# A change to a kernel

A Trainium2 kernel in raw Bass. Each change is traced through the code before it is run; then its result is given, and at the end why.

## The kernel

This version passes the check below. Parts that the changes do not touch are left out, as marked.

~~~python
import itertools
from contextlib import ExitStack
import concourse.bass as bass
from concourse import mybir
ALU = mybir.AluOpType
ACT = mybir.ActivationFunctionType
AX = mybir.AxisListType
F32 = mybir.dt.float32
BF16 = mybir.dt.bfloat16
I32 = mybir.dt.int32
U8 = mybir.dt.uint8
F16 = mybir.dt.float16
U32 = mybir.dt.uint32
P = 128
WIN = 32
S = P // WIN
LN_EPS = 1e-5
BIG = 1e30
LN_SCALE = 1024.0
TOP_SCALE = 2.0 ** 14
# ... lines 21 to 30 stand in the diff
)
LEAD_PLAN = (
    [("gram_q", 0, "next"), ("norms_q", 2, "next"), ("gram_o", 0, "next"), ("norms_o", 2, "next"), ("xT0", 1, "next"), ("xT1", 3, "next"), ("ctxT", 6, "next"), ("KV", 7, "next"), ("Q0", 1, "next")]
    + [("Q1", 3, "next"), ("vnorm", 4, "next")]
)
BANK = {item: bank for item, bank, _ in PLAN + LEAD_PLAN}
def flamingo_block(nc, x, ctx_rows, mask, g_attn, g_ffn, wq, wk, wv, wo, gate_w, gate_r, gate_b, w1, b1, w2, b2, out):
    TOK, DM = x.shape
    NBATCH, KEYS, _ = ctx_rows.shape
    NQ = TOK // NBATCH
    U = 2 * NQ
    DUOS = TOK // (2 * U)
    NB = NBATCH // DUOS
    KC = DM // P
    NG, DH, HG = 8, 16, 4
    J = NG // S
    HP = HG // 2
    HALF = P // J
    OC = S * DH + S
    NE = 3
# ... lines 51 to 57 left out
    def in_turn(turn, bank, before=None):
        n = 0
        for item, b, kind in (LEAD_PLAN if turn.kind == "lead" else PLAN):
# ... lines 61 to 77 left out
    def ring_parts(D):
        at, n = 2 * U * D % RING, 2 * U
        first = min(n, RING - at)
        return [(slice(at, at + first), slice(0, first))] + ([(slice(0, n - first), slice(first, n))] if first < n else [])
    ACT_TILES, ROW_TILES = 3, 4
    RING = ACT_TILES * P
    class Turn:
        def __init__(self, kind, D, second=False, general=False):
# ... lines 86 to 88 left out
        def before(self, item, bank=None):
            bank = BANK[item] if item else bank
            at = in_turn(self, bank, item) if item else 0
            for D in range(-1, self.D):
                at += in_turn(turn_of(D), bank)
            return at
    def turn_of(D, general=False):
        kind = {-1: "lead", 0: "first", DUOS - 1: "last", DUOS: "tail"}.get(D, "mid")
        return Turn(kind, D, second=D == 1, general=general)
    def all_turns(body, general=False):
        for D in range(-1, DUOS + 1):
# ... lines 100 to 106 left out
    with ExitStack() as stack:
        def sb(name, shape, dt=F32):
            return stack.enter_context(nc.sbuf_tensor(name, shape, dt))
        def sem(name):
            return stack.enter_context(nc.semaphore(name))
        bank = [stack.enter_context(nc.psum_tensor(f"bank{i}", [P, 512], F32)) for i in range(8)]
# ... lines 113 to 121 left out
        b2_sb = sb("b2_sb", [P, NE, DM])
        gw_sb = sb("gw_sb", [P, KC * NE])
        gw_split = sb("gw_split", [P, 2, KC * NE], F16)
# ... lines 125 to 131 stand in the diff
        un_q = sb("un_q", [P, 2])
# ... lines 133 to 140 left out
        ident = sb("ident", [P, P])
# ... lines 142 to 173 left out
        x_sb = sb("x_sb", [U, 2, DM])
# ... lines 175 to 182 stand in the diff
        PT = sb("PT", [P, NB, HP * J, U])
        O_sb = sb("O_sb", [U, NB, HP * J, OC])
# ... lines 185 to 191 stand in the diff
        on_root = sb("on_root", [P, 1])
        on_scale = sb("on_scale", [P, 1])
        un_on = sb("un_on", [P, 1])
        OT = sb("OT", [P, 2, 2, HG, 2, NQ], F16)
        xr = sb("xr", [U, 2, DM])
        x1 = sb("x1", [U, 2, DM])
        ln2_st = sb("ln2_st", [U, 2, 6])
# ... lines 199 to 207 stand in the diff
        silu_u = sb("silu_u", [P, 2, 2, 2 * U])
# ... lines 209 to 232 left out
        bank_full = [sem(f"bank_full{i}") for i in range(8)]
# ... lines 234 to 249 left out
        w_hi = sem("w_hi")
# ... lines 251 to 257 stand in the diff
        b2_loaded = sem("b2_loaded")
# ... lines 259 to 280 left out
        xn_ready = sem("xn_ready")
# ... lines 282 to 287 left out
        v_taken = sem("v_taken")
# ... lines 289 to 299 left out
        h_ready = sem("h_ready")
        h_summed = sem("h_summed")
# ... lines 302 to 328 left out
        def full(eng, turn, item):
            eng.wait_ge(bank_full[BANK[item]], turn.before(item) + 1)
            return bank_free[BANK[item]]
        def taken(eng, turn, item):
            eng.wait_ge(bank_free[BANK[item]], turn.before(item) + 1)
# ... lines 334 to 345 left out
        def carried(eng):
            eng.sem_inc(waits_carried, 1)
# ... lines 348 to 355 left out
        def _(sp):
            sp.dma_start(x_sb[:], x_v[0]).then_inc(x_loaded, 16)
# ... lines 358 to 373 left out
            def load_context(N):
                for b in range(NB):
                    sp.dma_start(ctx_sb[WIN * b:WIN * (b + 1), :], ctx_v[N, b, bass.ds(start, WIN), :]).then_inc(ctx_loaded, 16)
            def body(turn, ahead=True):
                D = turn.D
                if turn.this:
                    if turn.kind != "first":
                        sp.wait_ge(ln2_stats, 2 * D)
# ... lines 382 to 396 stand in the diff
                    if turn.this:
                        sp.wait_ge(bank_full[BANK["O1"]], turn.before("O1") + 1)
                        carried(sp)
# ... lines 400 to 404 left out
                if turn.kind == "lead":
                    sp.wait_ge(consts_ready, 1)
                    spread_context_values()
                    sp.dma_start(b2_sb[:].rearrange("p e d -> p (e d)"), b2.broadcast_to([P, NE * DM])).then_inc(b2_loaded, 16)
                if turn.this:
                    def window(n, first_key, last):
                        sp.wait_ge(g_pe, n * G_PE + 1)
                        carried(sp)
                        for b in range(NB):
                            sp.dma_start(g_ctx[WIN * b:WIN * (b + 1), :],
                                         ctx_v[D, b, bass.ds(first_key, WIN), :]).then_inc(g_loaded, 16)
# ... lines 416 to 421 stand in the diff
                    for k, p, u, r in pieces_of(D - 1):
                        sp.dma_start(tile_coefs[p, k % ROW_TILES, :], coefs[r, u, :]).then_inc(coefs_moved, 16)
                if turn.third:
# ... lines 425 to 432 left out
                        sp.dma_start(tile_rows[p, k % ROW_TILES, :], x1[r, u, :]).then_inc(rows_moved, 16)
# ... lines 434 to 439 stand in the diff
                    sp.wait_ge(y_ready, k + 1)
                    sp.dma_start(out_v[k], tile_rows[:, k % ROW_TILES, :]).then_inc(y_stored, 16)
# ... lines 442 to 448 stand in the diff
            with sp.If(one_window > 0):
                for D in range(-1, DUOS + 1):
                    body(turn_of(D), ahead=D < DUOS - 2)
# ... lines 452 to 456 left out
        def _(pool):
            steps = [0]
            g = nc.gpsimd
            def norm_one(N, lead=False):
                pool.wait_ge(ln1_mean, 2 * N + 2)
                g.tensor_tensor(ln1_r[:, 0, :], ln1_mv[:, :, 1], eps_col[:], ALU.add)
                g.tensor_tensor(ln1_r[:, 3, :], ln1_mv[:, :, 0], minus_one[:], ALU.mult).then_inc(ln1_step, 1)
                pool.wait_ge(ln1_step, 3 * N + 1)
                g.tensor_tensor(ln1_r[:, 1, :], ln1_r[:, 0, :], minus_half[0:U, 0:2], ALU.pow).then_inc(ln1_step, 1)
                pool.wait_ge(ln1_step, 3 * N + 2)
# ... lines 467 to 469 left out
                pool.wait_ge(ln1_step, 3 * N + 3)
# ... lines 471 to 484 left out
            for half in range(2):
                rows = slice(HALF * half, HALF * (half + 1))
# ... lines 487 to 595 left out
        def _(sca):
# ... lines 597 to 599 left out
            def square_sum(col, src):
# ... lines 601 to 603 left out
                a.activation(b1_junk[:, 0:n], src, ACT.Square, accum_out=sq[:, col:col + 1]).then_inc(norms_summed, 1)
                squared[0] += 1
            def round_weights(c0, c1, n):
                sca.wait_ge(scales_ready, n)
                for c in range(c0, c1):
                    if c >= AHEAD:
                        sca.wait_ge(w_lo, c - AHEAD + 1)
                    a.activation(w_split[:, c, 0, :], w_slots[:, c + AHEAD, :], ACT.Copy,
                                 scale=scale_of(c)).then_inc(w_hi, 1)
# ... lines 613 to 618 left out
            a.activation(rows_junk, mask_sb[0:NQ, :], ACT.Copy, accum_out=row_count[:]).then_inc(rows_counted, 1)
# ... lines 620 to 622 left out
            def body(turn, opening=False):
                D = turn.D
                def exps(i):
                    taken(sca, turn, f"S{i}")
                    b = i // J * J
                    at = pair_scores(probs[:, b:b + 2], i)
                    a.activation(at, at, ACT.Exp).then_inc(probs_ready, 1)
# ... lines 630 to 638 left out
                def round_act(i, src, D=D):
                    e, half = divmod(i, 2)
                    for at, part in ring_parts(D - 1):
                        last = a.activation(act[:, 0, e, 2 * half:2 * half + 2, at], src[:, :, part], ACT.Copy,
                                            scale=scale[:, N_ACT + e:N_ACT + e + 1])
                    last.then_inc(act_hi, 1)
                def round_silu(D=D):
                    for i in (4, 5):
                        sca.wait_ge(acted, 2 * (D - 1) + i - 3)
                        round_act(i, silu_u[:, i % 2], D)
# ... lines 649 to 663 stand in the diff
                                 ACT.Copy).then_inc(free, 1)
                def normalise(N):
                    sca.wait_ge(ln1_rstd, N + 1)
                    for u in range(2):
                        a.activation(xn[:, u, :], x_sb[:, u, :], ACT.Identity, bias=ln1_r[:, 3, u:u + 1],
                                     scale=ln1_r[:, 2, u:u + 1]).then_inc(xn_ready, 1)
                def turned_context():
                    free = full(sca, turn, "ctxT")
                    a.activation(ctxT_sb[:].rearrange("p k n -> p (k n)"), bank[BANK["ctxT"]][:], ACT.Copy).then_inc(free, 1)
                def queries(i):
                    free = full(sca, turn, f"Q{i}")
                    a.activation(QT[:, :, 2 * i:2 * i + 2, :].rearrange("p b c q -> p c b q"),
                                 bank[BANK[f"Q{i}"]][:, 0:4 * U].rearrange("p (c b q) -> p c b q", c=2, b=NB),
                                 ACT.Copy, scale=un_q[:, 0:1]).then_inc(free, 1)
                def count_rows(N):
                    for u in range(2):
                        sca.wait_ge(h_ready, 2 * N + u + 1)
                        a.activation(h_abs[:, u, :], h[:, u, :], ACT.Abs, accum_out=h_sum[:, u:u + 1]).then_inc(h_summed, 1)
                def gate_exps():
# ... lines 683 to 700 left out
                if turn.kind == "lead":
# ... lines 702 to 710 left out
                    a.activation(b1_half[:], b1_sb[:, 2, :], ACT.Copy, scale=0.5).then_inc(gains_ready, 1)
                    for e in range(NE):
# ... lines 713 to 723 stand in the diff
                if turn.kind == "first":
# ... lines 725 to 764 left out
                if turn.this:
                    def window(n, first_key, last):
                        sca.wait_ge(g_pe, n * G_PE + 2)
                        a.activation(g_ctxT[:].rearrange("p k n -> p (k n)"), G_BANK[0][:], ACT.Copy).then_inc(g_act, 1)
# ... lines 769 to 772 left out
                    def after():
                        sca.wait_ge(g_divided, 2 * (D + 1))
                        a.activation(g_junk, g_On, ACT.Square, accum_out=g_sq[:]).then_inc(g_squared, 1)
# ... lines 776 to 780 left out
                if turn.prev:
                    up(3, ACT.Gelu, b1_sb[:, 1, :], un_up[:, 1:2]).then_inc(bank_free[BANK["up3"]], 1)
                    for i in (2, 3):
                        taken(sca, turn, f"up{i}")
                        round_act(i, act_t[:, i])
# ... lines 786 to 792 stand in the diff
                    gate_exps()
                if turn.second:
# ... lines 795 to 808 left out
                if turn.kind == "first":
                    round_weights(W1, W1 + AHEAD, 3)
                if turn.this:
                    for u in range(2):
# ... lines 813 to 818 stand in the diff
                        queries(1)
                    if turn.kind != "first":
                        count_rows(D)
            body(Turn("lead", -1), opening=True)
# ... lines 823 to 831 left out
        def _(dve):
# ... lines 833 to 854 left out
            def split_weights(c0, c1):
                for c in range(c0, c1):
                    dve.wait_ge(w_hi, c + 1)
                    v.scalar_tensor_tensor(w_split[:, c, 1, :], w_slots[:, c + AHEAD, :], scale_of(c),
                                           w_split[:, c, 0, :], ALU.mult, ALU.subtract).then_inc(w_lo, 1)
# ... lines 860 to 866 stand in the diff
            lead = Turn("lead", -1)
# ... lines 868 to 881 left out
            first, last, none = verdict[:, 0:1], verdict[:, 1:2], verdict[:, 2:3]
# ... lines 883 to 898 left out
            free = full(dve, lead, "norms_q")
            v.tensor_scalar(sq_all[:, N_Q:N_O], bank[BANK["norms_q"]][:, 0:2], TINY, None, ALU.max).then_inc(free, 1)
# ... lines 901 to 903 left out
            v.tensor_scalar(un_q[:, 0:1], unscale[:, N_Q:N_Q + 1], DH ** -0.5 / LN_SCALE, None, ALU.mult)
            v.tensor_scalar(un_q[:, 1:2], unscale[:, N_Q + 1:N_Q + 2], 1.0 / LN_SCALE, None, ALU.mult).then_inc(scales_ready, 1)
            split_weights(WQ, WQ + 2)
# ... lines 907 to 915 stand in the diff
            dve.wait_ge(verdict_ready, 1)
# ... lines 917 to 938 left out
            def body(turn):
                D = turn.D
                def scores(i):
                    src = bank[BANK[f"S{i}"]][0:U, :].rearrange("p (t k) -> p t k", k=WIN)
                    free = full(dve, turn, f"S{i}")
                    v.tensor_reduce(top[:, i, :], src, AX.X, ALU.max).then_inc(top_ready, 1)
                    dve.wait_ge(top_ready, NB * D + i + 1)
                    b = i // J * J
                    v.tensor_tensor(pair_scores(probs[:, b:b + 2], i).rearrange("p t (s k) -> p t s k", k=WIN),
                                    src.rearrange("p (t s) k -> p t s k", s=S),
                                    top[:, i, :].rearrange("p (t s) -> p t s", s=S).unsqueeze(3)
                                    .broadcast_to([U, 2 * HP, S, WIN]), ALU.subtract).then_inc(free, 1)
# ... lines 951 to 956 left out
                def down(i, turn=turn):
                    e, u = divmod(i, 2)
                    if u >= len(turn.tiles):
                        return
                    free = full(dve, turn, f"dn{i}")
                    slot = turn.tiles[u] % ROW_TILES
                    row = tile_rows[:, slot, :]
                    added = row
                    if e:
                        taken(dve, turn, f"dn{i - 2}")
                    else:
                        dve.wait_ge(coefs_moved, 16 * pieces_before(turn.D))
                        dve.wait_ge(rows_moved, 16 * pieces_before(turn.D))
                        if turn.kind == "tail":
                            if u == 0:
                                dve.wait_ge(rows_added, 1)
                            else:
                                bias_rows(u)
                            added = b2_sum[:, u, :]
                    ended = turn.kind == "tail" and e == NE - 1
                    v.scalar_tensor_tensor(row, bank[BANK[f"dn{i}"]][:], tile_coefs[:, slot, NE + e:NE + e + 1],
                                           added, ALU.mult, ALU.add).then_inc(y_ready if ended else free, 1)
# ... lines 979 to 986 left out
                def combine():
                    if D > 1:
                        dve.wait_ge(coefs_moved, 16 * pieces_before(D - 1))
                    free = full(dve, turn, "rank")
# ... lines 991 to 996 left out
                def next_keys():
                    free = full(dve, turn, "KV")
                    dve.wait_ge(v_taken, D + 2)
                    v.tensor_tensor(KB[:], bank[BANK["KV"]][:, 0:P].rearrange("p (b k) -> p b k", b=NB).unsqueeze(2)
                                    .broadcast_to([P, NB, S, WIN]),
                                    own_sel[:].unsqueeze(1).unsqueeze(3).broadcast_to([P, NB, S, WIN]),
                                    ALU.mult).then_inc(free, 1)
# ... lines 1004 to 1013 left out
                def add_attention(u):
                    free = full(dve, turn, f"W{u}")
                    v.scalar_tensor_tensor(x1[:, u, :], bank[BANK[f"W{u}"]][0:U, :], un_on[0:U, 0:1], xr[:, u, :],
                                           ALU.mult, ALU.add).then_inc(free, 1)
# ... lines 1018 to 1027 left out
                def next_stats(N):
                    dve.wait_ge(x_loaded, 16 * (N + 1))
                    for u in range(2):
                        norm_stats(u, x_sb, ln1_st, ln1_mv, ln1_stats, ln1_mean, 2 * N + u + 1)
                def value_norm():
                    free = full(dve, turn, "vnorm")
                    if turn.this:
                        dve.wait_ge(on_normed, D + 1)
                    v.tensor_copy(v_norm[:], bank[BANK["vnorm"]][:, 0:1]).then_inc(free, 1)
                def attention_norm():
                    dve.wait_ge(bank_free[BANK["vnorm"]], turn.before(None, BANK["vnorm"]))
# ... lines 1039 to 1049 left out
                def split_output(rows=range(2)):
                    for u in rows:
                        free = full(dve, turn, f"O{u}")
# ... lines 1053 to 1058 left out
                        last.then_inc(free, 1)
                def upper_norms():
                    free = full(dve, turn, "norms_up")
# ... lines 1062 to 1064 left out
                    v.scalar_tensor_tensor(sq_all[:, N_ACT:N_W2], src[:, NE:2 * NE], 2.0, sq_all[:, N_ACT:N_W2],
                                           ALU.mult, ALU.add).then_inc(free, 1)
# ... lines 1067 to 1069 left out
                def upper_scales():
                    scales(2, N_W1, N_W2)
# ... lines 1072 to 1084 stand in the diff
                    ins.then_inc(gate_step, 1)
                    dve.wait_ge(gate_step, GATE_STEPS * (D - 1) + gate_steps[0])
                if turn.kind == "lead":
                    nstep(v.tensor_scalar(gw_split[:, 0, :], gw_sb[:], scale[:, N_Q + 1:N_Q + 2], None, ALU.mult))
                    v.scalar_tensor_tensor(gw_split[:, 1, :], gw_sb[:], scale[:, N_Q + 1:N_Q + 2], gw_split[:, 0, :],
                                           ALU.mult, ALU.subtract).then_inc(gate_weights, 1)
# ... lines 1091 to 1093 left out
                    free = full(dve, turn, "norms_o")
                    v.tensor_scalar(sq_all[:, N_O:N_W1], bank[BANK["norms_o"]][:, 0:1], TINY, None, ALU.max).then_inc(free, 1)
# ... lines 1096 to 1100 left out
                    value_norm()
                if turn.kind == "first":
# ... lines 1103 to 1119 stand in the diff
                    invert_sums(1)
                if turn.kind == "first":
# ... lines 1122 to 1135 left out
                if turn.prev:
                    free = full(dve, turn, "gate")
# ... lines 1138 to 1146 left out
                    v.scalar_tensor_tensor(sc[:], parts[:, :, 0, :], un_q[0:U, 1:2],
                                           sc[:], ALU.mult, ALU.add).then_inc(free, 1)
# ... lines 1149 to 1151 left out
                    v.tensor_tensor(sc[:], sc[:], gt[:, 3, :].unsqueeze(2).broadcast_to([U, 2, NE]),
                                    ALU.subtract).then_inc(logits_ready, 1)
# ... lines 1154 to 1229 left out
                if turn.kind == "first":
                    if turn.general:
                        attention_scale()
                    split_output((0,))
# ... lines 1234 to 1244 stand in the diff
                if turn.third:
                    free = full(dve, turn, "late")
                    taken(dve, turn_of(1), "dn2")
                    v.scalar_tensor_tensor(tile_rows[:, 0, :], bank[BANK["late"]][:], tile_coefs[:, 0, 2 * NE - 1:2 * NE],
                                           tile_rows[:, 0, :], ALU.mult, ALU.add).then_inc(free, 1)
# ... lines 1250 to 1289 left out
                if turn.this and turn.kind != "first" and not turn.second:
                    split_output()
                if turn.prev and not turn.second:
                    split_act(4, silu_u[:, 0])
# ... lines 1294 to 1300 stand in the diff
                        dve.wait_ge(rows_moved, 16 * pieces_before(D))
                    add_attention(0)
                    if turn.second:
                        gate_up(4)
                    add_attention(1)
# ... lines 1306 to 1320 stand in the diff
                                    ALU.max).then_inc(free, 1)
                    taken(dve, turn, "norms_down")
# ... lines 1323 to 1334 left out
        def _(pe):
# ... lines 1336 to 1352 left out
            def transposes(dst, src, rows):
                for k in range(KC):
                    last = t.transpose(dst[:, k * rows:(k + 1) * rows], src[:, k * P:(k + 1) * P], ident[0:rows, 0:rows])
                return last
# ... lines 1357 to 1391 left out
            def probs_item(dst, b):
                for i in range(HP * J):
                    at = (i % J * HP + i // J) * U
# ... lines 1395 to 1402 left out
            def turned_output_item(dst, b):
                at = b % 2 * HG * NQ
# ... lines 1405 to 1416 left out
            def body(turn, opening=False):
                D = turn.D
                def item(name, turn=turn):
                    at = turn.before(name)
                    if not (isinstance(at, int) and at == 0):
                        pe.wait_ge(bank_free[BANK[name]], at)
                    return bank[BANK[name]]
                def done(name, ins):
                    ins.then_inc(bank_full[BANK[name]], 1)
# ... lines 1426 to 1429 left out
                def do_probs(b):
# ... lines 1431 to 1433 left out
                    else:
                        pe.wait_ge(probs_scaled, NB * D + b - 1 + 2 * (turn.kind == "first"))
# ... lines 1436 to 1443 left out
                def do_up(i):
# ... lines 1445 to 1448 left out
                    for m in range(2):
# ... lines 1450 to 1456 stand in the diff
                    e, u = divmod(i, 2)
                    if u >= len(turn.tiles):
                        return
                    at = turn.tiles[u] % ACT_TILES * P
                    dst = item(f"dn{i}", turn)
                    if u == 0:
                        pe.wait_ge(w_lo, W2 + (e + 1) * KC)
                        pe.wait_ge(act_ready, 6 * (D - 1) + 2 * e + 2)
                    done(f"dn{i}", down_chain(dst, e, at))
# ... lines 1466 to 1473 left out
                def do_rank():
                    dst = item("rank")
                    pe.wait_ge(ranks_ready, D)
                    done("rank", t.matmul(dst[0:U, 0:4 * NE], first_sel[:].rearrange("p a q -> p (a q)"),
                                          rank_hot[:].rearrange("p u r e -> p (u r e)"), start=True, stop=True))
# ... lines 1479 to 1491 stand in the diff
                    dst = item(name)
                    for e in range(n):
                        last = gram(dst[:, e * P:(e + 1) * P], c0 + e * KC, KC)
                    done(name, last)
# ... lines 1496 to 1499 left out
                def do_value_norm():
                    dst = item("vnorm")
                    pe.wait_ge(v_taken, D + 2)
                    done("vnorm", t.matmul(dst[:, 0:1], ones[:], v_sq[:], start=True, stop=True))
                def turn_x():
                    for u in range(2):
# ... lines 1506 to 1516 stand in the diff
                    done("ctxT", transposes(dst, ctx_sb, P))
                def do_keys_values():
                    dst = item("KV")
# ... lines 1520 to 1536 left out
                if turn.kind == "lead":
# ... lines 1538 to 1547 left out
                    pe.wait_ge(gate_weights, 1)
# ... lines 1549 to 1563 stand in the diff
                    do_scores(2)
                if turn.kind == "first":
# ... lines 1566 to 1568 left out
                if turn.next:
# ... lines 1570 to 1586 stand in the diff
                if turn.prev:
                    do_up(0)
                    do_up(1)
                if turn.kind == "first":
                    pe.wait_ge(bank_free[4], turn.before(None, 4))
# ... lines 1592 to 1602 left out
                if turn.this:
                    do_output(0)
                    do_output(1)
                    def window(n, first_key, last):
# ... lines 1607 to 1613 left out
                        for b in range(NB):
                            score_item(G_BANK[3], b).then_inc(g_pe, 1)
                            pe.wait_ge(g_act, n * G_ACT + 1 + 2 * b + 2)
                            probs_item(G_BANK[0], b).then_inc(g_pe, 1)
# ... lines 1618 to 1624 stand in the diff
                            window(D * (WINDOWS + 1) + c, c * WIN, False)
# ... lines 1626 to 1628 left out
                        for u in range(2):
                            for b in range(2):
                                for hp in range(HP):
                                    at = (b * HP + hp) * U
# ... lines 1633 to 1639 left out
                        carried(pe)
                if turn.kind == "first":
# ... lines 1642 to 1648 stand in the diff
                if turn.prev:
                    if turn.kind == "tail":
# ... lines 1651 to 1666 stand in the diff
                        dst = item(f"W{u}")
                        taken(pe, turn, f"O{u}")
# ... lines 1669 to 1675 left out
                        else:
                            done(f"W{u}", split_chain(dst[0:U, :], pairs))
                if turn.second:
# ... lines 1679 to 1684 stand in the diff
                        do_down(5)
                if turn.kind == "first":
# ... lines 1687 to 1697 left out
def kernel(**inputs):
# ... lines 1699 to 1704 left out
    B, NQ, DM = x.shape
    NG, HG, DH = 8, 4, 16
    KC = DM // P
    def rows(a):
# ... lines 1709 to 1734 left out
~~~

## The check

Each version is built for the chip and then run in the instruction-level simulator with its race detector on. The run must end, and the outputs must be finite and agree with the reference within bounds. A version can fail by a data race, a semaphore race, a deadlock, NaN or inf, wrong values, a read of memory that it has not written, or a refusal by the build. The simulator fills memory that was never written with NaN and refuses most reads of bytes that still belong to an earlier tile.

## Change 1, to the kernel above

~~~diff
--- before.py
+++ after.py
@@ -21,10 +21,10 @@
 EXPONENT = 0x7F800000
 TINY = 1e-30
 PLAN = (
-    [("ctxT", 6, "next"), ("S0", 0, "this"), ("S1", 1, "this"), ("hT0", 4, "prev"), ("hT1", 5, "prev")]
+    [("ctxT", 6, "next"), ("S0", 0, "this"), ("S1", 1, "this")]
     + [("S2", 2, "this"), ("S3", 3, "this"), ("gram_up", 5, "prep"), ("KV", 7, "next"), ("norms_up", 5, "prep"), ("gate", 6, "prev"), ("up0", 4, "prev"), ("up1", 5, "prev")]
     + [("PT0", 0, "this"), ("PT1", 1, "this"), ("up2", 4, "prev"), ("PT2", 2, "this"), ("PT3", 3, "this"), ("up3", 5, "prev")]
-    + [("O0", 0, "this"), ("O1", 2, "this"), ("xT0", 1, "next"), ("xT1", 3, "next"), ("vnorm", 4, "next"), ("late", 7, "third")]
+    + [("O0", 0, "this"), ("O1", 2, "this"), ("vnorm", 4, "next"), ("late", 7, "third")]
     + [("gram_down", 6, "prep"), ("up4", 6, "prev"), ("up5", 7, "prev"), ("Q0", 1, "next"), ("Q1", 3, "next")]
     + [("dn0", 5, "prev"), ("rank", 4, "prev"), ("dn1", 1, "prev"), ("dn2", 3, "prev"), ("dn3", 6, "prev")]
     + [("W0", 0, "this"), ("W1", 2, "this"), ("dn4", 5, "prev"), ("dn5", 7, "prev"), ("norms_down", 7, "prep")]
@@ -125,7 +125,6 @@
         N_Q, N_O, N_W1, N_ACT, N_W2, NORMS = 0, 2, 3, 3 + NE, 3 + 2 * NE, 3 + 3 * NE
         sq = sb("sq", [P, NORMS])
         sq_all = sb("sq_all", [P, NORMS])
-        gram_junk = sb("gram_junk", [P, NE, P], BF16)
         root = sb("root", [P, NORMS])
         scale = sb("scale", [P, NORMS])
         unscale = sb("unscale", [P, NORMS])
@@ -175,8 +174,9 @@
         ln1_st = sb("ln1_st", [U, 2, 6])
         ln1_mv = sb("ln1_mv", [U, 2, 2])
         ln1_r = sb("ln1_r", [U, 4, 2])
-        xn = sb("xn", [U, 2, DM])
-        xnT = sb("xnT", [P, 2, KC, 2, U], F16)
+        xn = x_sb
+        x16 = sb("x16", [U, 2, 2, DM], F16)
+        xnT = sb("xnT", [P, 2, 2, KC, U], F16)
         QT = sb("QT", [P, NB, HG, NQ])
         top = sb("top", [U, NB, HP * J * S])
         probs = sb("probs", [U, NB, HP * J * S, WIN])
@@ -185,7 +185,6 @@
         sums = sb("sums", [U, NB, HP * J * S])
         sum_rec = sb("sum_rec", [U, NB, HP * J * S])
         v_sb = sb("v_sb", [P, P])
-        v_junk = sb("v_junk", [P, P], BF16)
         v_sq = sb("v_sq", [P, 1])
         v_norm = sb("v_norm", [P, 1])
         on_all = sb("on_all", [P, 1])
@@ -199,9 +198,11 @@
         ln2_mv = sb("ln2_mv", [U, 2, 2])
         ln2_r = sb("ln2_r", [U, 2, 3])
         h = sb("h", [U, 2, DM])
-        h_abs = sb("h_abs", [U, 2, DM], BF16)
+        abs_junk = sb("abs_junk", [P, 2, DM], BF16)
+        h_abs = abs_junk[0:U]
         h_sum = sb("h_sum", [U, 2])
-        hT = sb("hT", [P, 2, KC, 2, U], F16)
+        h16 = sb("h16", [U, 2, 2, DM], F16)
+        hT = sb("hT", [P, 2, 2, KC, U], F16)
         act = sb("act", [P, 2, NE, KC, RING], F16)
         b1_junk = sb("b1_junk", [P, KC * NE])
         act_t = sb("act_t", [P, 4, 2, 2 * U])
@@ -251,7 +252,11 @@
         w_lo = sem("w_lo")
         gate_weights = sem("gate_weights")
         xT_hi = sem("xT_hi")
+        xT_lo = sem("xT_lo")
+        xT_moved = sem("xT_moved")
         hT_hi = sem("hT_hi")
+        hT_lo = sem("hT_lo")
+        hT_moved = sem("hT_moved")
         acted = sem("acted")
         act_hi = sem("act_hi")
         w2_loaded = sem("w2_loaded")
@@ -382,15 +387,31 @@
                         carried(sp)
                     sp.dma_start(xr[:], x_v[D]).then_inc(xr_loaded, 16)
                 def load_rows():
-                    sp.wait_ge(xn_ready, 2 * (D + 2))
+                    sp.wait_ge(xT_lo, 2 * (D + 1))
                     carried(sp)
                     sp.dma_start(x_sb[:], x_v[D + 2]).then_inc(x_loaded, 16)
                 if ahead:
                     sp.wait_ge(ctx_read, D + 2)
                     carried(sp)
                     load_context(D + 2)
-                    if turn.kind != "lead":
-                        load_rows()
+                def turn_next_x():
+                    before = turn_of(D - 1)
+                    sp.wait_ge(bank_full[BANK["Q1"]], before.before("Q1") + 1)
+                    carried(sp)
+                    for u in range(2):
+                        sp.wait_ge(xT_lo, 2 * D + u + 1)
+                        carried(sp)
+                        sp.dma_start_transpose(xnT[:, u].rearrange("p s k t -> p (s k) t"),
+                                               x16[:, u].rearrange("p s d -> p (s d)")).then_inc(xT_moved, 16)
+                def turn_rows():
+                    if turn.prev:
+                        sp.wait_ge(bank_full[BANK["up5"]], turn.before("up5") + 1)
+                        carried(sp)
+                    for u in range(2):
+                        sp.wait_ge(hT_lo, 2 * D + u + 1)
+                        carried(sp)
+                        sp.dma_start_transpose(hT[:, u].rearrange("p s k t -> p (s k) t"),
+                                               h16[:, u].rearrange("p s d -> p (s d)")).then_inc(hT_moved, 16)
                 def spread_context_values():
                     sp.wait_ge(v_taken, D + 2)
                     carried(sp)
@@ -416,6 +437,9 @@
                     if turn.general:
                         all_windows(sp, D, window)
                     if turn.next:
+                        turn_next_x()
+                        if ahead:
+                            load_rows()
                         spread_context_values()
                 if turn.prev:
                     sp.wait_ge(coef_ready, D)
@@ -434,6 +458,7 @@
                 if turn.this:
                     sp.wait_ge(ln2_stats, 2 * D + 2)
                     move_rows(True, FIRST_TILE[D - 1] if D else 0)
+                    turn_rows()
                 for k in turn.tiles:
                     if turn.second:
                         break
@@ -442,7 +467,7 @@
                 if turn.this:
                     move_rows(False, FIRST_TILE[D])
             load_context(0)
-            sp.wait_ge(xn_ready, 2)
+            sp.wait_ge(bank_full[BANK["xT1"]], 1)
             sp.dma_start(x_sb[:], x_v[1]).then_inc(x_loaded, 16)
             sp.wait_ge(verdict_ready, 1)
             one_window = sp.value_load(verdict_i[0:1, 1:2], min_val=0, max_val=1)
@@ -649,15 +674,26 @@
                 def turned_x():
                     for u in range(2):
                         full(sca, turn, f"xT{u}")
-                        a.activation(xnT[:, 0, :, u, :], bank[BANK[f"xT{u}"]][:, 0:KC * U].rearrange("p (k t) -> p k t", k=KC),
+                        a.activation(xnT[:, u, 0], bank[BANK[f"xT{u}"]][:, 0:KC * U].rearrange("p (k t) -> p k t", k=KC),
                                      ACT.Copy, scale=LN_SCALE).then_inc(xT_hi, 1)
+                def round_x():
+                    if D:
+                        sca.wait_ge(xT_moved, 32 * D)
+                    for u in range(2):
+                        sca.wait_ge(xn_ready, 2 * (D + 1) + u + 1)
+                        a.activation(x16[:, u, 0, :], xn[:, u, :], ACT.Copy, scale=LN_SCALE).then_inc(xT_hi, 1)
+                def round_rows(u):
+                    if D and u == 0:
+                        sca.wait_ge(hT_moved, 32 * D)
+                    sca.wait_ge(h_ready, 2 * D + u + 1)
+                    a.activation(h16[:, u, 0, :], h[:, u, :], ACT.Copy, scale=LN_SCALE).then_inc(hT_hi, 1)
                 def values():
                     full(sca, turn, "KV")
                     if turn.kind != "lead":
                         sca.wait_ge(v_spread, 16 * NB * S * (D + 1))
                         carried(sca)
                     a.activation(v_sb[:], bank[BANK["KV"]][:, P:2 * P], ACT.Copy)
-                    a.activation(v_junk[:], bank[BANK["KV"]][:, P:2 * P], ACT.Square, accum_out=v_sq[:]).then_inc(v_taken, 1)
+                    a.activation(abs_junk[:, 0, 0:P], bank[BANK["KV"]][:, P:2 * P], ACT.Square, accum_out=v_sq[:]).then_inc(v_taken, 1)
                 def take_probs(b):
                     free = full(sca, turn, f"PT{b}")
                     a.activation(PT[:, b].rearrange("p t q -> p (t q)"), bank[BANK[f"PT{b}"]][:, 0:HP * J * U],
@@ -713,11 +749,6 @@
                         square_sum(N_ACT + e, b1_sb[:, e, :])
                 if turn.next and turn.kind == "mid":
                     turned_context()
-                if turn.prev:
-                    for u in range(2):
-                        full(sca, turn, f"hT{u}")
-                        a.activation(hT[:, 0, :, u, :], bank[BANK[f"hT{u}"]][:, 0:KC * U].rearrange("p (k t) -> p k t", k=KC),
-                                     ACT.Copy, scale=LN_SCALE).then_inc(hT_hi, 1)
                 if turn.second:
                     count_rows(D - 1)
                     round_weights(W1 + 2 * KC, W1 + 2 * KC + 2, 3)
@@ -786,7 +817,7 @@
                 if turn.kind == "first":
                     round_output()
                 if turn.next and turn.kind != "lead":
-                    turned_x()
+                    round_x()
                 if turn.second:
                     round_weights(W2, W2 + KC, 4)
                 if turn.prev and turn.kind != "tail":
@@ -813,6 +844,7 @@
                         sca.wait_ge(ln2_rstd, 2 * D + u + 1)
                         a.activation(h[:, u, :], x1[:, u, :], ACT.Identity, bias=ln2_r[:, u, 2:3],
                                      scale=ln2_r[:, u, 1:2]).then_inc(h_ready, 1)
+                        round_rows(u)
                     if turn.kind == "first":
                         round_weights(W1 + AHEAD, W1 + 2 * KC, 3)
                         queries(0)
@@ -860,7 +892,7 @@
             def gram_sums(turn, name, col, n):
                 free = full(dve, turn, name)
                 for e in range(n):
-                    last = v.tensor_tensor_reduce(gram_junk[:, e, :], bank[BANK[name]][:, e * P:(e + 1) * P], ident[:], 1.0, 0.0,
+                    last = v.tensor_tensor_reduce(silu_u[:, e % 2, e // 2, 0:P], bank[BANK[name]][:, e * P:(e + 1) * P], ident[:], 1.0, 0.0,
                                                   ALU.mult, ALU.add, sq[:, col + e:col + e + 1]).then_inc(grams_summed, 1)
                 dve.wait_ge(grams_summed, {N_Q: 1, N_O: 2, N_W1: 2 + NE, N_W2: 2 + 2 * NE}[col])
                 dve.sem_inc(free, 1)
@@ -907,9 +939,9 @@
             def turned_x(turn):
                 for u in range(2):
                     free = full(dve, turn, f"xT{u}")
-                    dve.wait_ge(xT_hi, 2 * (turn.D + 1) + u + 1)
-                    v.scalar_tensor_tensor(xnT[:, 1, :, u, :], bank[BANK[f"xT{u}"]][:, 0:KC * U].rearrange("p (k t) -> p k t", k=KC),
-                                           LN_SCALE, xnT[:, 0, :, u, :], ALU.mult, ALU.subtract).then_inc(free, 1)
+                    dve.wait_ge(xT_hi, u + 1)
+                    v.scalar_tensor_tensor(xnT[:, u, 1], bank[BANK[f"xT{u}"]][:, 0:KC * U].rearrange("p (k t) -> p k t", k=KC),
+                                           LN_SCALE, xnT[:, u, 0], ALU.mult, ALU.subtract).then_inc(free, 1)
             turned_x(lead)
             split_weights(WQ + 2, WO)
             dve.wait_ge(start_ready, 1)
@@ -1072,13 +1104,16 @@
                     v.tensor_scalar(un_up[:, 0:NE], unscale[:, N_W1:N_ACT], 1.0 / LN_SCALE, None, ALU.mult)
                     v.tensor_scalar(un_up[:, NE:NE + 1], unscale[:, N_ACT - 1:N_ACT], 0.5 / LN_SCALE, None,
                                     ALU.mult).then_inc(scales_ready, 1)
-                def low_rows():
+                def low_x():
                     for u in range(2):
-                        free = full(dve, turn, f"hT{u}")
-                        dve.wait_ge(hT_hi, 2 * (D - 1) + u + 1)
-                        v.scalar_tensor_tensor(hT[:, 1, :, u, :],
-                                               bank[BANK[f"hT{u}"]][:, 0:KC * U].rearrange("p (k t) -> p k t", k=KC),
-                                               LN_SCALE, hT[:, 0, :, u, :], ALU.mult, ALU.subtract).then_inc(free, 1)
+                        dve.wait_ge(xT_hi, 2 * (D + 1) + u + 1)
+                        v.scalar_tensor_tensor(x16[:, u, 1, :], xn[:, u, :], LN_SCALE, x16[:, u, 0, :],
+                                               ALU.mult, ALU.subtract).then_inc(xT_lo, 1)
+                def low_rows(rows=range(2)):
+                    for u in rows:
+                        dve.wait_ge(hT_hi, 2 * D + u + 1)
+                        v.scalar_tensor_tensor(h16[:, u, 1, :], h[:, u, :], LN_SCALE, h16[:, u, 0, :],
+                                               ALU.mult, ALU.subtract).then_inc(hT_lo, 1)
                 gate_steps = [0]
                 def gstep(ins):
                     gate_steps[0] += 1
@@ -1103,17 +1138,11 @@
                     if not turn.general:
                         attention_norm()
                     split_weights(WO, WO + 1)
-                if turn.second:
-                    low_rows()
-                if turn.this:
-                    scores(0)
-                if turn.prev and not turn.second:
-                    low_rows()
-                if turn.this:
-                    scores(1)
                 if turn.kind == "tail":
                     down(5, Turn("last", DUOS - 1))
                 if turn.this:
+                    scores(0)
+                    scores(1)
                     scores(2)
                     scores(3)
                     invert_sums(0)
@@ -1234,11 +1263,13 @@
                     upper_norms()
                     split_weights(WO + 2, W1)
                     split_output((1,))
+                    low_x()
                     upper_scales()
                     if not turn.general:
                         next_keys()
                 if turn.next and turn.kind != "lead":
-                    turned_x(turn)
+                    if turn.kind != "first":
+                        low_x()
                     value_norm()
                 if turn.this and turn.kind != "first":
                     attention_scale()
@@ -1294,7 +1325,8 @@
                     split_act(5, silu_u[:, 1])
                     down(0)
                     down(1)
-                    down(2)
+                    if turn.kind != "last":
+                        down(2)
                 if turn.this:
                     dve.wait_ge(xr_loaded, 16 * (D + 1))
                     if D:
@@ -1306,15 +1338,24 @@
                 if turn.second:
                     down(0)
                     down(2)
+                    low_rows()
                     gate_up(5)
+                if turn.kind == "last":
+                    down(2)
+                    low_rows((0,))
                 if turn.prev and not turn.second:
                     down(3)
+                    if turn.kind == "last":
+                        low_rows((1,))
                     down(4)
+                    if turn.kind == "mid":
+                        low_rows()
                     if turn.kind != "last":
                         down(5)
                 if turn.kind == "first":
                     split_weights(W1, W1 + KC)
                     gram_sums(turn, "gram_down", N_W2, NE)
+                    low_rows()
                     split_weights(W1 + KC, W1 + 2 * KC)
                     free = full(dve, turn, "norms_down")
                     v.tensor_scalar(sq_all[:, N_W2:NORMS], bank[BANK["norms_down"]][:, 0:NE], TINY, None,
@@ -1450,7 +1491,7 @@
                         k0 = 2 * half + m
                         last = split_chain(dst[:, m * 2 * U:(m + 1) * 2 * U],
                                            [(lambda s, k=k: w_split[:, W1 + e * KC + k, s, k0 * P:(k0 + 1) * P],
-                                             lambda s, k=k: hT[:, s, k, :, :].rearrange("p u t -> p (u t)"))
+                                             lambda s, k=k: hT[:, :, s, k, :])
                                             for k in range(KC)])
                     done(f"up{i}", last)
                 def do_down(i, turn=turn):
@@ -1479,13 +1520,16 @@
                 def do_queries(items=range(2)):
                     for i in items:
                         dst = item(f"Q{i}")
-                        taken(pe, turn, "xT0")
-                        taken(pe, turn, "xT1")
+                        if turn.kind == "lead":
+                            taken(pe, turn, "xT0")
+                            taken(pe, turn, "xT1")
+                        else:
+                            pe.wait_ge(xT_moved, 32 * (D + 1))
                         for m in range(2):
                             c = 2 * i + m
                             last = split_chain(dst[:, m * 2 * U:(m + 1) * 2 * U],
                                                [(lambda s, k=k: w_split[:, WQ + k, s, c * P:(c + 1) * P],
-                                                 lambda s, k=k: xnT[:, s, k, :, :].rearrange("p u t -> p (u t)"))
+                                                 lambda s, k=k: xnT[:, :, s, k, :])
                                                 for k in range(KC)])
                         done(f"Q{i}", last)
                 def do_grams(name, c0, n):
@@ -1506,11 +1550,6 @@
                         dst = item(f"xT{u}")
                         pe.wait_ge(xn_ready, 2 * (D + 1) + u + 1)
                         done(f"xT{u}", transposes(dst, xn[:, u, :], U))
-                def turn_rows():
-                    for u in range(2):
-                        dst = item(f"hT{u}")
-                        pe.wait_ge(h_ready, 2 * (D - 1) + u + 1)
-                        done(f"hT{u}", transposes(dst, h[:, u, :], U))
                 def turn_context():
                     dst = item("ctxT")
                     pe.wait_ge(ctx_loaded, 16 * NB * (D + 2))
@@ -1549,15 +1588,11 @@
                     return
                 if turn.next and turn.kind == "mid":
                     turn_context()
-                if turn.second:
-                    turn_rows()
                 if turn.this:
                     if turn.kind == "first" or turn.second:
                         for name in ("Q0", "Q1", "KV"):
                             pe.wait_ge(bank_free[BANK[name]], turn.before(None, BANK[name]))
                     do_scores(0)
-                if turn.prev and not turn.second:
-                    turn_rows()
                 if turn.kind == "tail":
                     do_down(5, Turn("last", DUOS - 1))
                 if turn.this:
@@ -1570,17 +1605,16 @@
                     do_keys_values()
                 if turn.prev:
                     dst = item("gate")
-                    taken(pe, turn, "hT0")
-                    taken(pe, turn, "hT1")
+                    pe.wait_ge(hT_moved, 32 * D)
                     pe.wait_ge(h_summed, 2 * D)
                     for u in range(2):
                         at = 2 * NE * u
                         for k in range(KC):
                             both, high = gw_split[:, :, k * NE:(k + 1) * NE], gw_split[:, 0, k * NE:(k + 1) * NE]
                             if k < KC - 1:
-                                t.matmul(dst[0:U, at:at + 2 * NE], hT[:, 0, k, u, :], both, start=k == 0, stop=False)
-                            t.matmul(dst[0:U, at:at + NE], hT[:, 1, k, u, :], high, start=False, stop=False)
-                        t.matmul(dst[0:U, at:at + 2 * NE], hT[:, 0, k, u, :], both, start=False, stop=True)
+                                t.matmul(dst[0:U, at:at + 2 * NE], hT[:, u, 0, k, :], both, start=k == 0, stop=False)
+                            t.matmul(dst[0:U, at:at + NE], hT[:, u, 1, k, :], high, start=False, stop=False)
+                        t.matmul(dst[0:U, at:at + 2 * NE], hT[:, u, 0, k, :], both, start=False, stop=True)
                     t.matmul(dst[0:U, 16:18], text_sel[:].rearrange("p a q -> p (a q)"), h_sum[:], start=True, stop=True)
                     done("gate", t.matmul(dst[0:U, 18:20], vision_sel[:].rearrange("p a q -> p (a q)"), h_sum[:],
                                           start=True, stop=True))
@@ -1618,7 +1652,7 @@
                             pe.wait_ge(g_dve, n * G_DVE + 4 + 6 * b + 5)
                             output_item(G_BANK[1], g_VB, b).then_inc(g_pe, 1)
                     if turn.general:
-                        for name in ("xT0", "xT1", "gram_down", "late"):
+                        for name in ("Q0", "Q1", "gram_down", "late"):
                             pe.wait_ge(bank_free[BANK[name]], turn.before(name))
                         carried(pe)
                         with pe.Fori(0, WINDOWS) as c:
@@ -1642,7 +1676,6 @@
                     pe.wait_ge(norms_summed, 1 + NE)
                     do_norms("norms_up", N_W1, N_W2, 2 + NE)
                 if turn.next:
-                    turn_x()
                     do_value_norm()
                 if turn.third:
                     do_late()
@@ -1651,16 +1684,18 @@
                         do_rank()
                     do_up(4)
                     do_up(5)
-                if turn.next and turn.kind == "mid":
+                if turn.second:
                     do_queries()
                 if turn.prev:
                     do_down(0)
                     if turn.kind != "tail":
                         do_rank()
+                    if turn.kind == "mid" and not turn.second:
+                        do_queries()
                     if not turn.second:
                         do_down(1)
-                        do_down(2)
                         if turn.kind != "last":
+                            do_down(2)
                             do_down(3)
                 if turn.this:
                     for u in range(2):
@@ -1679,6 +1714,7 @@
                     do_down(2)
                 elif turn.prev:
                     if turn.kind == "last":
+                        do_down(2)
                         do_down(3)
                     do_down(4)
                     if turn.kind != "last":
~~~

### Trace

1. The diff, hunk by hunk.
- PLAN: drops hT0 (bank 4), hT1 (5), xT0 (1), xT1 (3). LEAD_PLAN keeps its xT0/xT1.
- Buffers: gram_junk and v_junk go; `xn = x_sb`; x16 and h16 are new; xnT and hT become [P, u, s, KC, U]; h_abs becomes a view of abs_junk.
- Semaphores: xT_lo, xT_moved, hT_lo and hT_moved are new.
- SP: load_rows moves and waits on xT_lo; turn_next_x and turn_rows issue DMA transposes; the opening load waits on bank_full[3].
- ACT: the lead's turned_x is re-indexed; round_x and round_rows are new; the Square junk goes to abs_junk; the hT block goes.
- DVE: gram junk goes to silu_u; low_x and low_rows write the fp16 low parts; down(2) moves in the last turn.
- PE: hT and non-lead xT transposes go; gate, up and queries read the new layouts, and gate and the non-lead queries wait on moved semaphores; queries, down(1) and down(2) are reordered; the general branch waits on Q0/Q1.

2. Bank counts. Bank 1 per mid turn is S1, PT1, Q0, dn1; bank 3 is S3, PT3, Q1, dn2; bank 4 is up0, up2, vnorm, rank; bank 5 is up1, up3, dn0, dn4. PE in a mid turn now issues down(0), rank, Q0, Q1, down(1), down(2), so Q0 precedes dn1 and Q1 precedes dn2. In the second turn Q0/Q1 come before down(0), also consistent. In the last turn there is no Q, and dn2 is issued after W0/W1 but before dn3; dn2 is alone in bank 3 after PT3. `in_turn` counts from the lists, so the removed items drop out of every count. In the lead, bank 3 holds xT1 then Q1, counts 1 and 2.

3. In-place x_sb. Does the opening load overwrite rows still being read? `sp.wait_ge(bank_full[BANK["xT1"]], 1)` needs the xT1 transposes, and the Trainium skill's TensorE page says matmuls complete in program order, so xT0 is finished too. The raw rows are not needed after normalise(0), since attention adds `xr`, loaded separately. The in-place ACTIVATE reads and writes identical elements, after ln1_rstd, which follows the DVE statistics. This closes.

4. Later loads. Turn 0 issues x_v[2] after `xT_lo >= 2`. low_x in turn 0 increments to 1 and 2, each after waiting xT_hi 3 and 4 (the lead gave 2). Thus both the ACT and DVE reads of x_sb are over. Turn D needs 2(D+1), with two increments per turn from turn 0: turn 3 needs 8 and gets 8. `ahead` stops the load at D = DUOS-2, while turn_next_x still runs there. The lead does not enter it, because the call sits inside `if turn.this`.

5. x16 and xnT. Turn 0 transposes after bank_full[3] reaches lead.before("Q1")+1 = 2, hence after all lead query reads. Completion is 16 per DMA, two per turn: 32 after turn 0, 64 after turn 1. PE waits `32 * (D + 1)`. Could the shared semaphore be filled by a later pair? The next pair waits for Q1 of this turn, which follows that PE wait, so only full totals can satisfy it. ACT waits `32 * D` before rewriting x16. Both directions close.

6. h16 and hT. At turn D ACT waits hT_moved 32*D before h16; DVE waits hT_hi 2D+u+1; SP waits hT_lo 2D+u+1 and, with prev, up5 of this turn. Gate and up0..up5 read the old hT and precede the increment of up5 on PE. PE in turn D+1 waits 32*(D+1), matching turns 0..D. The next pair cannot be issued before up5 of that turn, so no mixed count exists. h itself is rewritten in the next turn only after new ln2 statistics, whose attention output lies beyond the gate's use on PE and beyond low_rows in DVE order.

7. Transpose operands. x16[:, u] flattens contiguous s and d to [U, 1024] with DM = 512; xnT[:, u] becomes [P, 8, U], block s*KC+k. The dtype is fp16, the destination SBUF and the issuer SP, as the Trainium skill's DMA page requires. The u step is 16U bytes and the block step 2U, so multiples of 16 for U satisfy the partition and 32-byte rules. The drawn shape is not printed, so that point cannot be computed. All printed transposes share one SP stream, so cross-stream corruption does not arise from these lines.

8. Matmul reads. `hT[:, :, s, k, :]` is [P, 2, U] against a 2U-wide output. A differing rank is already exercised by gate's `gw_split[:, :, ...]` against a flat 2*NE output. The order is u then t in both, so columns match the old layout. Gate's `hT[:, u, 0, k, :]` is [P, U]. Hi and lo values are computed by the same scale-and-subtract, only before the transpose instead of after.

9. Junk sharing. silu_u[:, e % 2, e // 2, 0:P] uses (0,0), (1,0), (0,1) for e = 0,1,2, within bounds if 2U >= 128. Could gram_down's junk land on live silu rows? Silu rows need up4 or up5 of turn 1, hence hT_moved 32, hence low_rows of the first turn, which stands after gram_sums and its grams_summed wait. Ordered. abs_junk is written only by ACT, whose queue is strict FIFO, and the printed code never reads it.

10. Deadlock, first turn. DVE low_x now precedes upper_scales. ACT needs round_output and then round_x; its `round_weights(..., 3)`, which needs upper_scales, comes later. DVE then reaches gram_sums and low_rows; ACT's round_rows has no hT_moved wait at D = 0. split_weights(W1, W1+KC) may need w_hi rounded after round_rows, and round_rows does not wait for DVE's low_rows.

11. Deadlock, mid turn. SP reaches turn_next_x before its wait on O1; low_x stands before the downs on DVE. PE down(0) and rank come ahead of Q0, and neither printed wait (act_ready 2, ranks_ready) names a query. SP's turn_rows precedes the tile stores, while DVE does low_rows before down(5) and needs no store of this turn first. In the last turn the order down(2), low_rows(0), down(3), low_rows(1), down(4) matches PE's dn2, dn3, dn4. In the second turn low_rows follows down(2), and SP's wait for up5 needs only the PE fill. ACT's exact position for mid queries is left out.

12. General branch. `turn.before("Q0")` and `("Q1")` drain banks 1 and 3 through PT1/PT3, the same point xT0/xT1 marked. The windows precede queries on PE. Any aliasing of hidden g_ buffers is left out.

13. Space. x16 and h16 add 4096 bytes each per partition; xn gives back 4096, gram_junk 768, v_junk 256: net growth 3072. The total cannot be formed.

14. Weighing. No printed line yields an unordered access or a wrong count. The riskiest access is the DMA transpose into hT over rows still used by up; `sp.wait_ge(bank_full[BANK["up5"]], ...)` closes it. The remaining risks are build acceptance of the transposes, space, and hidden ACT order. The forecast is a pass.

Verdict before the run: it passes the check (chance of passing: 77 in 100).

### Result

The version failed with a data race.

~~~text
RaceCondition: Single-core race (core 0)
WRITE(abs_junk) without proper synchronization with prior op WRITE(abs_junk) which is Activation instruction #64, but this WRITE is only synchronized with Activation instructions through #63.
Prior Instruction I-2269 : ACT Activation wait:S[h_ready]>=1 out=[dt.bfloat16@abs_junk_set:[[1024, 112], [1, 512]], dt.float32@h_sum_set:[[2, 112], [1, 1]]] in=[dt.float32@h_set:[[1024, 112], [1, 512]], 0, 1, 0] func=ActivationFunctionType.Abs  update:S[h_summed]++1
Current Instruction I-2285 : ACT Activation out=[dt.bfloat16@abs_junk_set:[[1024, 128], [1, 128]], dt.float32@v_sq_set:[[1, 128], [1, 1]]] in=[dt.float32@bank7_set+128:[[512, 128], [1, 128]], 0, 1, 0] func=ActivationFunctionType.Square  update:S[v_taken]++1
~~~

## Trying a fix

Both writes are ACT's: the prior `Abs`, instruction #64, comes from `count_rows(0)` with `u` = 0 (`h_ready` 1, 112 partitions, columns 0 to 511); the current `Square`, from `values()`, writes columns 0 to 127. The Square's known order stops at #63. Moving its junk from `v_junk` to `abs_junk[:, 0, 0:P]` set this off. Step 9 took FIFO order for completion order, but nothing before the Square waits for that Abs. KV does not supply it: PE issues `do_keys_values()` before the gate's `h_summed` wait. The Square must wait for `h_summed` at 2*D, two increments for each of rows 0 to D-1. This keeps the shared buffer. The gram junk in `silu_u` is already closed by `grams_summed`.

~~~diff
--- before.py
+++ after.py
@@ -694,4 +694,6 @@
                         carried(sca)
                     a.activation(v_sb[:], bank[BANK["KV"]][:, P:2 * P], ACT.Copy)
+                    if D > 0:
+                        sca.wait_ge(h_summed, 2 * D)
                     a.activation(abs_junk[:, 0, 0:P], bank[BANK["KV"]][:, P:2 * P], ACT.Square, accum_out=v_sq[:]).then_inc(v_taken, 1)
                 def take_probs(b):
~~~

The wait orders both Abs writes of the previous rows before the Square, and no space is added. In turn 1 the message itself places `count_rows(0)` before this Square, so 2 is reachable; later turns count at the end of the turn before. In the other direction, Abs waits for `h_ready`, raised by ACT after the Square. Extra increments follow the wait on ACT. A hidden fault in the transposes or later turns remains the main risk; a pass is likelier. Chance of passing: 76 in 100.

The patched version passed the check.

The pass confirms that the `h_summed` wait cures the fault for the check; the patched version was not run on a chip. It is a real ordering, placed before the Square alone. It keeps the shared buffer. The try's "must wait for `h_summed` at 2*D" asks for one count more than the shared bytes need: the Abs with `u` = 1 writes `abs_junk[:, 1, :]`, which the Square does not touch, so 2*D - 1 would already cover the Abs with `u` = 0. The forecast's order of Square before `h_ready` rests on left-out calls of `values`, so it is a likely reading.

## Why change 1 failed

The rule comes from the message: the second of two overlapping ACT writes needs a proven completion of the first, even though one engine issues both. Before the change `h_abs` and `v_junk` were separate tensors, so the two junk outputs shared no bytes and needed no order.

The printed code never reads either junk output, and the sums go to the separate `h_sum` and `v_sq`. As far as the printed code shows, no result would change whichever write landed last. The checker objects to the missing ordering itself.

On a chip. Only the checker objects to this; by the code and the pages no harm to the result on a chip follows (not run).

The trace in hindsight. Step 9 says "abs_junk is written only by ACT, whose queue is strict FIFO, and the printed code never reads it". Those facts hold; the step went wrong in closing there, with no wait between the two writes that proves the first complete. That argues harmlessness on the chip, but the check asks whether completion is proven. The Trainium skill's page "ScalarE: Activation LUTs" states that back-to-back activations overlap by about 93 ns, so queue order is not that proof.

Looking in `values` for a wait on the Abs writes would have shown none on `h_summed`. The code waits on its own engine's semaphore elsewhere, as DVE does with `dve.wait_ge(top_ready, NB * D + i + 1)`. Step 14 repeats the error with "No printed line yields an unordered access".

Step 7 left U open. The message shows 112, a multiple of 16, so its alignment condition holds, and the patched version passed with the transposes in place. Step 13's net growth of 3072 bytes recounts correctly. The runs showed no second fault.

To carry over. When a change folds separate scratch outputs into one buffer, look for a proven completion between every pair of overlapping writes in both directions, also on one engine and for bytes nobody reads; this race detector did not accept ACT's queue order as that proof. The rule does not reach PE's accumulating matmuls on one row tile: those of the gate write one region in turn with no wait between them, and the patched version passed.
